# A change to a kernel

A Trainium2 kernel in raw Bass for eight cores. Each change is traced through the code before it is run; then its result is given, and at the end why.

## The inputs

From the reference program:

~~~python
kernel_name = 'mk_sandwich_d1_jaxref_1024_826f98'
def setup_inputs(seed: int = 0):
    np.random.seed(seed)
    _w = jnp.asarray
    def _L0_attn_setup():
        import math
        import jax, jax.numpy as jnp
        import numpy as np
        N_HEAD = 16
        STEP_DIM = 4
        def _make_mask(T):
            m = jnp.tril(jnp.ones((T, T), dtype=jnp.float32))
            cols = jnp.arange(T)
            keep_col = cols % STEP_DIM != STEP_DIM - 1
            return m * keep_col[None, :].astype(jnp.float32)
        key = jax.random.key(seed)
        ks = jax.random.split(key, 9)
        B, T, C = (2, 2048, 1024)
        s = 1.0 / math.sqrt(C)
        return {'x': jax.random.normal(ks[0], (B, T, C), dtype=jnp.float32), 'Wq': jax.random.normal(ks[1], (C, C), dtype=jnp.float32) * s, 'bq': jnp.zeros((C,), dtype=jnp.float32), 'Wk': jax.random.normal(ks[2], (C, C), dtype=jnp.float32) * s, 'bk': jnp.zeros((C,), dtype=jnp.float32), 'Wv': jax.random.normal(ks[3], (C, C), dtype=jnp.float32) * s, 'bv': jnp.zeros((C,), dtype=jnp.float32), 'Wp': jax.random.normal(ks[4], (C, C), dtype=jnp.float32) * s, 'bp': jnp.zeros((C,), dtype=jnp.float32)}
    _L0_attn_in = _L0_attn_setup()
    def _L0_ffn_setup():
        import jax, jax.numpy as jnp
        import numpy as np
        NUM_OPS, B, T, D = (8, 8, 512, 1024)
        key = jax.random.key(seed)
        k1, k2, k3, k4 = jax.random.split(key, 4)
        x = jax.random.normal(k1, (B, T, D), dtype=jnp.float32)
        W = jax.random.normal(k2, (NUM_OPS, D, D), dtype=jnp.float32) * 0.02
        b = jnp.zeros((NUM_OPS, D), dtype=jnp.float32)
        logits = 0.001 * jax.random.normal(k3, (NUM_OPS,), dtype=jnp.float32)
        u = jax.random.uniform(k4, (NUM_OPS,), dtype=jnp.float32, minval=1e-06, maxval=1.0 - 1e-06)
        return {'x': x, 'W': W, 'b': b, 'logits': logits, 'u': u}
    _L0_ffn_in = _L0_ffn_setup()
    _d = {
        "L0_attn_x": _L0_attn_in["x"],
        "L0_attn_Wq": _L0_attn_in["Wq"],
        "L0_attn_bq": _L0_attn_in["bq"],
        "L0_attn_Wk": _L0_attn_in["Wk"],
        "L0_attn_bk": _L0_attn_in["bk"],
        "L0_attn_Wv": _L0_attn_in["Wv"],
        "L0_attn_bv": _L0_attn_in["bv"],
        "L0_attn_Wp": _L0_attn_in["Wp"],
        "L0_attn_bp": _L0_attn_in["bp"],
        "L0_ffn_W": _L0_ffn_in["W"],
        "L0_ffn_b": _L0_ffn_in["b"],
        "L0_ffn_logits": _L0_ffn_in["logits"],
        "L0_ffn_u": _L0_ffn_in["u"],
    }
    _x0 = _d["L0_attn_x"]
    _d["L0_attn_x"] = jax.random.normal(jax.random.fold_in(jax.random.key(seed), 1), (4, 4096, 1024), dtype=_x0.dtype)
    del _x0
    return _d
~~~

## The kernel

This version passes the check below. Parts that the changes do not touch are left out, as marked.

~~~python
import numpy as np
import ml_dtypes
import concourse.bass as bass
import concourse.mybir as mybir
from concourse.bass_utils import run_bass_kernel_spmd
from concourse.bass_core_rust import IndirectOffsetOnAxis
F32 = mybir.dt.float32
BF16 = mybir.dt.bfloat16
I32 = mybir.dt.int32
AF = mybir.ActivationFunctionType
ALU = mybir.AluOpType
AX = mybir.AxisListType
B, T, C, H, D = 4, 4096, 1024, 16, 64
KT = 3072
TQ = 2048
NT = 4
EPS = 1e-5
SBUF_LOW = 2176
SBUF_HIGH = 229368
LOG8 = float(np.log(8.0))
BAND = 86
N0 = [0, 84, 170, 256, 340, 426]
DIAG = [[0], [1], [2, 5], [3, 4]]
def host_masks(r):
    m = np.zeros((128, 6, BAND), dtype=np.float32)
    for j in range(6):
        key = 128 * j + np.arange(128)
        pos = 4 * (key // 3) + key % 3
        query = 2 * (N0[j] + np.arange(BAND)) + r
        m[:, j, :] = pos[:, None] <= query[None, :]
    return np.ascontiguousarray(m.reshape(128, 6 * BAND))
def steps_of(t):
    full = [[(c, 0, 512, 0)] for c in range(6 * t)]
    diag = []
    for js in DIAG:
        off, parts = 0, []
        for j in js:
            parts.append((6 * t + j, N0[j], 512 - N0[j], off))
            off += 512 - N0[j]
        diag.append(parts)
    return full + diag
STEPS = []
FIRST, LAST = [], []
# ... lines 44 to 48 left out
NP = len(STEPS) // 2
BASE = [FIRST[8 * t] for t in range(NT)]
COUNT = [LAST[8 * t + 7] + 1 - FIRST[8 * t] for t in range(NT)]
TAIL = [12, 13, 14, 15]
def masked(s):
    k, parts = STEPS[s]
    return parts[0][0] >= 6 * (k // 8)
def unit_us(u):
    return {"K": 1.32, "Q": 1.73, "V": 1.73, "N": 0.4, "C": 0.2, "O": 1.73, "F": 1.73}[u[0]]
def proj_units(n):
    q = [("Q", n, e) for e in range(8)]
    k0, k1 = [[("K", g, e) for e in range(8)] for g in (2 * n, 2 * n + 1)]
    v0, v1 = [[("V", g, sc, eh) for sc in range(3) for eh in range(2)] for g in (2 * n, 2 * n + 1)]
    k0 = k0[:3] + [("N", "Q", n, 0)] + k0[3:6] + [("N", "Q", n, 1)] + k0[6:]
    v0 = v0[:3] + [("N", "K", 2 * n, 0)] + v0[3:5] + [("N", "K", 2 * n, 1)] + v0[5:]
    v1 = v1[:2] + [("N", "K", 2 * n + 1, 0)] + v1[2:4] + [("N", "K", 2 * n + 1, 1)] + v1[4:] + [("C", n)]
    return q + k0 + v0 + k1 + v1
def lead_units():
    t = [("T", i) for i in range(10)]
    k0, k1 = [[("K", g, e) for e in range(8)] for g in (0, 1)]
    q = [("Q", 0, e) for e in range(8)]
    v = [("V", g, sc, eh) for g in (0, 1) for sc in range(3) for eh in range(2)]
    out = t[:3] + k0[:2] + t[3:4] + k0[2:4] + t[4:5] + k0[4:6] + t[5:6] + k0[6:]
    out += k1[:1] + t[6:7] + k1[1:3] + t[7:8] + k1[3:4] + [("N", "K", 0, 0)] + k1[4:5] + t[8:9] + k1[5:7] + t[9:]
    out += k1[7:] + [("N", "K", 0, 1)] + q[:4] + [("N", "K", 1, 0)] + q[4:] + [("N", "K", 1, 1)]
    out += v[:2] + [("N", "Q", 0, 0)] + v[2:5] + [("N", "Q", 0, 1)] + v[5:8] + [("C", 0)] + v[8:]
    return out
def post_units():
    o = [[("O", s, eh) for eh in range(2)] for s in range(16)]
    f = [[("F", s, eh) for eh in range(2)] for s in range(16)]
    mid = o[0] + o[1]
    for s in range(2, 12):
        mid += o[s] + f[s - 2]
    mid += f[10] + f[11]
    return mid
# ... lines 84 to 96 left out
def whole(u):
    return (u, 0, 8 if u[0] in "KQVOF" else 1)
def step_us(s):
    return sum(w for _, _, w, _ in STEPS[s][1]) / 512
# ... lines 101 to 113 left out
def token_tiles():
    def kv(g):
        return [("kv", 384 * g + 128 * i, g % 2, 128 * i) for i in range(3)]
    def qt(n):
        return [("q", 512 * n + 128 * i, 2, 128 * i) for i in range(4)]
    out = kv(0) + kv(1) + qt(0)
    for n in range(1, 4):
        out += qt(n) + kv(2 * n) + kv(2 * n + 1)
    return out
TILES = token_tiles()
Q_TILE = [6, 10, 20, 30]
KV_TILE = [0, 3, 14, 17, 24, 27, 34, 37]
def make_order():
    ln = {i: 5.0 + 2.7 * i for i in range(10)}
# ... lines 128 to 134 left out
    ln = {i: x - lead_us for i, x in ln.items()}
# ... lines 136 to 168 left out
        elif u[0] in "KQ":
# ... lines 170 to 227 left out
    act.append((-400.0, "warm", 0))
    act.append((ln[9] + 3.0, "gumbel", 0))
    dve.append((ln[9] + 12.0, "select", 0))
    dve.append((ln[39] + 4.4, "ones", 0))
    for m in range(NP):
        for a in range(2):
            x = begin[m] + 0.4 + 1.1 * a
# ... lines 235 to 267 left out
PE_Q, DVE_Q, ACT_Q, POOL_Q, SP_Q = make_order()
def numbers(queue, *kinds):
    out = {}
    for _, kind, key in queue:
        if kind in kinds:
            out[key] = len(out) + 1
    return out
UNITS = [part[0] for _, kind, part in PE_Q if kind == "unit" and part[1] == 0]
UNIT_N = {u: i + 1 for i, u in enumerate(UNITS)}
EVD_N = numbers(DVE_Q, "evict")
EVA_N = numbers(ACT_Q, "evict")
SQ_N = numbers(DVE_Q, "square")
SQUARES = list(SQ_N)
NORM_N = numbers(DVE_Q, "norm")
MASK_N = numbers(POOL_Q, "mask")
ZADD_N = numbers(DVE_Q, "zadd")
FADD_N = numbers(DVE_Q, "fadd")
BROWS = 16
def build_nc():
    nc = bass.Bass("TRN2", target_bir_lowering=False, dynamic_dma_scratch_size=2048)
    xq_d = nc.dram_tensor("xq", [TQ, C], F32, kind="ExternalInput").ap()
    xkv_d = nc.dram_tensor("xkv", [KT, C], F32, kind="ExternalInput").ap()
    wq_d = nc.dram_tensor("wq", [C, C], F32, kind="ExternalInput").ap()
    wk_d = nc.dram_tensor("wk", [C, C], F32, kind="ExternalInput").ap()
    wv_d = nc.dram_tensor("wv", [C, C], F32, kind="ExternalInput").ap()
    wp_d = nc.dram_tensor("wp", [C, C], F32, kind="ExternalInput").ap()
    bq_d = nc.dram_tensor("bq", [128, 8], F32, kind="ExternalInput").ap()
    bk_d = nc.dram_tensor("bk", [128, 8], F32, kind="ExternalInput").ap()
    bv_d = nc.dram_tensor("bv", [1, C], F32, kind="ExternalInput").ap()
    bp_d = nc.dram_tensor("bp", [1, C], F32, kind="ExternalInput").ap()
    wf_d = nc.dram_tensor("wf", [8 * C, C], F32, kind="ExternalInput").ap()
    bf_d = nc.dram_tensor("bf", [8, C], F32, kind="ExternalInput").ap()
    lu_d = nc.dram_tensor("lu", [1, 16], F32, kind="ExternalInput").ap()
    mk_d = nc.dram_tensor("mk", [128, 6 * BAND], F32, kind="ExternalInput").ap()
    out_d = nc.dram_tensor("out", [TQ, C], F32, kind="ExternalOutput").ap()
    zscr_d = nc.dram_tensor("zscr", [32, C], F32, kind="Internal").ap()
# ... lines 304 to 306 left out
    sel_c[64:128, 16:32] = 1.0
    cbf_c = nc.inline_tensor(
        np.concatenate([sel_c, np.full((128, 128), 1.0 / 16.0, dtype=ml_dtypes.bfloat16),
                        np.eye(128, dtype=ml_dtypes.bfloat16)], axis=1), name="c_bf").ap()
    cf = np.zeros((128, 24), dtype=np.float32)
    cf[:, 0:8] = 8 - np.arange(8)[None, :]
    cf[:, 8:16] = 128 * np.arange(8)[None, :] + part[:, None]
# ... lines 314 to 318 left out
    def sb(name, shape, dt):
        size = int(np.prod(shape[1:])) * (2 if dt == BF16 else 4)
        place[name] = top[0]
        top[0] += (size + 31) // 32 * 32
        assert top[0] <= SBUF_HIGH
        return nc.alloc_sbuf_tensor_at(name, shape, dt, offset=place[name])
    def over(name, shape, dt, home, skip=0):
        return nc.alloc_sbuf_tensor_at(name, shape, dt, offset=place[home] + skip)
    Ksb = sb("Ksb", [128, 8, 8, 384], BF16)
    Vsb = sb("Vsb", [128, 24, 1040], BF16)
    QY = sb("QY", [128, NT, 8, 512], BF16)
    wkb = sb("wkb", [128, 8, C], BF16)
    wqb = sb("wqb", [128, 8, C], BF16)
    wvb = sb("wvb", [128, 8, C], BF16)
    Pr = sb("Pr", [128, 4, 2, 512], BF16)
    fmA = sb("fmA", [128, 8, 384], BF16)
    fmB = sb("fmB", [128, 8, 384], BF16)
    yev = [sb(f"yev{i}", [65, C], F32) for i in range(2)]
    zb = sb("zb", [64, C], F32)
    bvb = sb("bvb", [128, C], F32)
    ksq = sb("ksq", [128, 2048], BF16)
    mk = sb("mk_sb", [128, 6, BAND], BF16)
    ln3Tb = sb("ln3Tb", [128, 8, 128], BF16)
    cbf = sb("cbf", [128, 288], BF16)
    cfs = sb("cfs", [128, 24], F32)
    bqc = sb("bqc", [128, 8], F32)
    bkc = sb("bkc", [128, 8], F32)
# ... lines 346 to 354 left out
    prodm = sb("prodm", [128, 8], BF16)
    cc = sb("cc", [128, 8], F32)
    negc = sb("negc", [128, 32], F32)
    zr = sb("zr", [128, 2, 8], F32)
    zi = sb("zi", [128, 2, 8], F32)
    lub = sb("lub", [128, 16], F32)
    gt = sb("gt", [128, 16], F32)
    gsc = sb("gsc", [128, 28], F32)
    gcol = sb("gcol", [128, 8], I32)
    gidx = sb("gidx", [128, 1], I32)
    xs_in = [over(f"xin{i}", [128, C], F32, "Vsb", 18 * 2080 + 4096 * i) for i in range(3)]
    fmQ = over("fmQ", [128, 8, 512], BF16, "Ksb", 6 * 6144)
    xs_lead = xs_in + [over(f"xq{i}", [128, C], F32, "QY", 8192 + 4096 * i) for i in range(6)] + [over("xz", [128, C], F32, "zb")]
    tok = [over(f"tok{i}", [128, C], BF16, "Ksb", 6 * 6144 + 8192 + 2048 * i) for i in range(2)]
# ... lines 369 to 381 left out
    ln3t = [ln3, over("ln3t", [128, C], BF16, "wvb", 8192)]
    fm = [fmA, fmB, fmQ]
    sps = [nc.alloc_psum_tensor(f"sps{i}", [128, 2, 512], F32) for i in range(2)]
    yab = nc.alloc_psum_tensor("yab", [128, 1024], F32)
    pjs = nc.alloc_psum_tensor("pj", [128, 2, 512], F32)
    pj = [pjs[:, i, :] for i in range(2)]
    tail_ps = [pjs[:], sps[0][:], sps[1][:], yab[:].rearrange("p (a f) -> p a f", a=2)]
    def sem(name):
        return nc.alloc_semaphore(name=name)
    s_lead = [sem(f"s_lead{i}") for i in range(10)]
# ... lines 392 to 404 left out
    s_fixed = sem("s_fixed")
# ... lines 406 to 412 left out
    s_apply = sem("s_apply")
    s_unit = sem("s_unit")
    s_evd = sem("s_evd")
# ... lines 416 to 425 left out
    s_mask = sem("s_mask")
    s_pv = sem("s_pv")
    s_ycopy = sem("s_ycopy")
    s_zrow = [sem(f"s_zrow{i}") for i in range(2)]
    s_zinv = sem("s_zinv")
    s_zout = sem("s_zout")
    s_zback = sem("s_zback")
    s_ynorm = sem("s_ynorm")
    s_res = [sem(f"s_res{i}") for i in range(4)]
    s_zadd = sem("s_zadd")
# ... lines 436 to 473 left out
    def evicted(u):
        if u[0] in "KQV":
            return (s_eva, EVA_N[u]) if u in EVA_N else (s_evd, EVD_N[u])
        if u[0] == "N":
            return s_norm, NORM_N[u]
        if u[0] == "C":
            return s_cmax, u[1] + 1
        return (s_zadd, ZADD_N[u[1:]]) if u[0] == "O" else (s_fadd, FADD_N[u[1:]])
    def fm_view(i):
        _, _, slot, col = TILES[i]
        return fm[slot][:, :, col:col + 128]
    def x_of(i):
        return xs_lead[i] if i < 10 else xs_in[i % 3]
    def turn_bank(i):
        return sps[i % 2][:, (i // 2) % 2, :].bitcast(BF16).rearrange("p (c f) -> p c f", c=8)
    def tensor_engine():
        PE = nc.tensor
        def wait_tiles(first, count):
            if first < 10:
                PE.wait_ge(s_feat, first + count)
            else:
                for i in (first + count - 2, first + count - 1):
                    PE.wait_ge(s_fm[i % 2], 16 * (i // 2 - 4))
        def turnin(i):
            PE.wait_ge(s_apply, i + 1)
            if i >= 4:
                PE.wait_ge(s_feat, i - 3)
            for c in range(8):
                mm = PE.transpose(turn_bank(i)[:, c, :], tok[i % 2][:, 128 * c:128 * c + 128], cbf[:, 160:288])
            mm.then_inc(s_turnin, 1)
        def unit(part):
# ... lines 505 to 544 left out
            elif u[0] == "O":
                _, s, eh = u
                t, j = s // 4, s % 4
                if j == 0 and eh == 0 and c0 == 0:
                    PE.wait_ge(s_ynorm, 16 * (t + 1))
                for c in range(c0, c1):
                    if s == 0 and eh == 0 and c % 4 == 0:
                        PE.wait_ge(s_w["wp", c // 4], 16)
# ... lines 553 to 563 left out
            if c1 == whole(u)[2]:
                mm.then_inc(s_unit, 1)
        def qk(m):
            for s in (2 * m, 2 * m + 1):
                k, parts = STEPS[s]
                t, hp = k // 8, k % 8
                if s == 2 * FIRST[8 * t]:
                    qk_ready(t)
                if s >= 2:
                    PE.wait_ge(s_exp, s - 1)
                for c, n0, w, off in parts:
                    g, kc = c // 3, 128 * (c % 3)
                    PE.matmul(sps[s % 2][:, 0, off:off + w], Ksb[0:64, g, hp, kc:kc + 128],
                              QY[0:64, t, hp, n0:n0 + w], start=True, stop=True, tile_position=(0, 0))
                    mm = PE.matmul(sps[s % 2][:, 1, off:off + w], Ksb[64:128, g, hp, kc:kc + 128],
                                   QY[64:128, t, hp, n0:n0 + w], start=True, stop=True, tile_position=(64, 0))
                mm.then_inc(s_qk, 1)
        def qk_ready(t):
            for u in (("K", 2 * t, 7), ("K", 2 * t + 1, 7), ("Q", t, 7)):
                ev_sem, ev_n = evicted(u)
                PE.wait_ge(ev_sem, ev_n)
        def pv(m):
            k, _ = STEPS[2 * m]
            t, hp = k // 8, k % 8
            if m == FIRST[k]:
                if hp == 0:
                    PE.wait_ge(s_evd, EVD_N["V", 2 * t + 1, 2, 1])
                if t == 3 and hp == 0:
                    PE.wait_ge(s_fixed, 4)
                if k > 0:
                    PE.wait_ge(s_ycopy, k)
            for s in (2 * m, 2 * m + 1):
                if masked(s):
                    PE.wait_ge(s_mask, MASK_N[s])
                else:
                    PE.wait_ge(s_exp, s + 1)
                _, parts = STEPS[s]
                for c, n0, w, off in parts:
                    first = s == 2 * FIRST[k]
                    final = s == 2 * LAST[k] + 1 and off + w == 428
                    for hd in range(2):
                        h = 2 * hp + hd
                        mm = PE.matmul(yab[0:65, 512 * hd + n0:512 * hd + n0 + w],
                                       Vsb[:, c, 65 * h:65 * h + 65], Pr[:, s % 4, hd, off:off + w],
                                       start=first, stop=final)
            mm.then_inc(s_pv, 1)
        def tail_begin(s, eh):
            bank = tail_ps[s - 12][:, eh, :]
            PE.matmul(bank, bsel[:], brow[0][:, 512 * eh:512 * eh + 512], start=True, stop=False)
            for c in range(7):
                PE.matmul(bank, QY[:, 3, c, 128 * (s - 12):128 * (s - 11)],
                          wpb[:, c, 512 * eh:512 * eh + 512], start=False, stop=False)
        def tail_end(s, eh):
            PE.matmul(tail_ps[s - 12][:, eh, :], QY[:, 3, 7, 128 * (s - 12):128 * (s - 11)],
                      wpb[:, 7, 512 * eh:512 * eh + 512], start=False, stop=True).then_inc(s_ot, 1)
        def tail_o(s):
            if s == 12:
                PE.wait_ge(s_brow, BROWS)
                PE.wait_ge(s_ynorm, 62)
                for u in UNITS[-2:]:
                    ev_sem, ev_n = evicted(u)
                    PE.wait_ge(ev_sem, ev_n)
            if s == 13:
                PE.wait_ge(s_exp, 2 * NP - 1)
            if s == 14:
                PE.wait_ge(s_exp, 2 * NP)
            if s == 15:
                PE.wait_ge(s_ycopy, 32)
            tail_begin(s, 0)
            if s < 15:
                tail_begin(s, 1)
            else:
                PE.wait_ge(s_ynorm, 64)
                for r in (12, 13, 14):
                    tail_end(r, 0)
                    tail_end(r, 1)
                tail_end(15, 0)
                tail_begin(15, 1)
                tail_end(15, 1)
        def tail_f(s):
            PE.wait_ge(s_turn[s % 2], 16 * (s // 2 + 1))
            for eh in range(2):
                bank = tail_ps[s - 12][:, eh, :]
                PE.matmul(bank, bsel[:], brow[1][:, 512 * eh:512 * eh + 512], start=True, stop=False)
                for c in range(8):
                    mm = PE.matmul(bank, ln3T[s % 2][:, c, :], wfb[:, c, 512 * eh:512 * eh + 512],
                                   start=False, stop=(c == 7))
                mm.then_inc(s_ft, 1)
        PE.wait_ge(s_cbf, 16)
        for _, kind, key in PE_Q:
# ... lines 654 to 658 left out
                qk(key)
            elif kind == "pv":
                pv(key)
            elif kind == "tailo":
                tail_o(key)
            else:
                tail_f(key)
    def vector_engine():
        V = nc.vector
        def stats(i):
            x, st = x_of(i), lnst[:, i % 2, :]
            if i < 10:
                V.wait_ge(s_lead[i], 16)
            else:
                V.wait_ge(s_tok[i % 3], 16 * ((i - 10) // 3 + 1))
            V.bn_stats(out=st[:, 0:6], in_=x[:, 0:512]).then_inc(s_bn, 1)
            V.bn_stats(out=st[:, 6:12], in_=x[:, 512:1024]).then_inc(s_bn, 1)
            V.wait_ge(s_bn, 2 * i + 2)
            V.bn_aggr(out=st[:, 12:14], in_=st[:, 0:12]).then_inc(s_stat, 1)
        def apply(i):
            st = lnst[:, i % 2, :]
            V.wait_ge(s_rstd, i + 1)
            if i >= 12:
                V.wait_ge(s_fm[i % 2], 16 * (i // 2 - 5))
            elif i >= 2:
                V.wait_ge(s_turnin, i - 1)
            V.tensor_scalar(out=tok[i % 2][:], in0=x_of(i)[:], scalar1=st[:, 12:13], scalar2=st[:, 15:16],
                            op0=ALU.subtract, op1=ALU.mult).then_inc(s_apply, 1)
        def evict(u):
            ps = pj[UNIT_N[u] % 2]
            V.wait_ge(s_unit, UNIT_N[u])
            if u[0] == "V":
                _, g, sc, eh = u
                if u == ("V", 0, 0, 0):
                    V.wait_ge(s_bv, 16)
                dst = Vsb[:, 3 * g + sc, :].rearrange("p (h c) -> p h c", c=65)[:, 8 * eh:8 * eh + 8, 0:64]
                V.tensor_tensor(out=dst, in0=ps[:].rearrange("p (h c) -> p h c", c=64),
                                in1=bvb[:, 512 * eh:512 * eh + 512].rearrange("p (h c) -> p h c", c=64),
                                op=ALU.add).then_inc(s_evd, 1)
            elif u[0] == "K":
                _, g, e = u
                V.tensor_scalar(out=Ksb[:, g, e, :], in0=ps[:, 0:384], scalar1=bkc[:, e:e + 1], scalar2=None,
                                op0=ALU.add).then_inc(s_evd, 1)
            else:
                _, t, e = u
                V.tensor_scalar(out=QY[:, t, e, :], in0=ps[:], scalar1=bqc[:, e:e + 1], scalar2=None,
                                op0=ALU.add).then_inc(s_evd, 1)
        def square(u):
            _, what, n, half = u
# ... lines 708 to 711 left out
            if what == "K":
                src = Ksb[:, n, 4 * half:4 * half + 4, :].rearrange("p e f -> p (e f)")
                V.tensor_tensor(out=ksq[:, 0:1536], in0=src, in1=src, op=ALU.mult).then_inc(s_sq, 1)
            else:
                src = QY[:, n, 4 * half:4 * half + 4, :].rearrange("p e f -> p (e f)")
                V.tensor_tensor(out=ksq[:], in0=src, in1=src, op=ALU.mult).then_inc(s_sq, 1)
        def norm(u):
            _, what, n, half = u
            ps = pj[UNIT_N[u] % 2]
            V.wait_ge(s_unit, UNIT_N[u])
            if what == "K":
                V.reduce_max(out=nkm[:, half, n:n + 1], in_=ps[:, 0:384], axis=AX.X).then_inc(s_norm, 1)
            else:
                V.reduce_max(out=nqm[:, half:half + 1], in_=ps[:], axis=AX.X).then_inc(s_norm, 1)
        def bound(n):
            V.wait_ge(s_norm, max(NORM_N["N", "K", 2 * n + 1, 1], NORM_N["N", "Q", n, 1]))
            V.reduce_max(out=dgt[:, 0:2], in_=nkm[:, :, 0:2 * n + 2], axis=AX.X).then_inc(s_bnd, 1)
            V.wait_ge(s_bnd, 4 * n + 1)
            V.tensor_tensor(out=dgt[:, 2:4], in0=dgt[:, 0:2], in1=nqm[:], op=ALU.mult).then_inc(s_bnd, 1)
            V.wait_ge(s_bnd, 4 * n + 2)
            for h in range(2):
                V.tensor_scalar(out=prodm[:, 4 * h:4 * h + 4], in0=cfs[:, 16 + 4 * h:20 + 4 * h],
                                scalar1=dgt[:, 2 + h:3 + h], scalar2=None, op0=ALU.mult).then_inc(s_bnd, 1)
        def cmax(n):
            V.wait_ge(s_unit, UNIT_N["C", n])
            V.tensor_scalar(out=cc[:], in0=pj[UNIT_N["C", n] % 2][:, 0:8], scalar1=1e-12, scalar2=None,
                            op0=ALU.max).then_inc(s_cmax, 1)
        def negate(n):
            V.wait_ge(s_croot, n + 1)
            V.tensor_scalar(out=negc[:, 8 * n:8 * n + 8], in0=cc[:], scalar1=0.5, scalar2=-1.0,
                            op0=ALU.add, op1=ALU.mult).then_inc(s_negc, 1)
        def select():
            V.wait_ge(s_gum, 2)
            V.tensor_tensor(out=gsc[:, 0:8], in0=lub[:, 0:8], in1=gt[:, 8:16], op=ALU.subtract).then_inc(s_sel, 1)
            V.wait_ge(s_sel, 1)
            V.reduce_max(out=gsc[:, 8:9], in_=gsc[:, 0:8], axis=AX.X).then_inc(s_sel, 1)
            V.wait_ge(s_sel, 2)
            V.tensor_scalar(out=gsc[:, 9:17], in0=gsc[:, 0:8], scalar1=gsc[:, 8:9], scalar2=None,
                            op0=ALU.is_ge).then_inc(s_sel, 1)
            V.wait_ge(s_sel, 3)
            V.tensor_tensor(out=gsc[:, 0:8], in0=gsc[:, 9:17], in1=cfs[:, 0:8], op=ALU.mult).then_inc(s_sel, 1)
            V.wait_ge(s_sel, 4)
            V.reduce_max(out=gsc[:, 17:18], in_=gsc[:, 0:8], axis=AX.X).then_inc(s_sel, 1)
            V.wait_ge(s_sel, 5)
            V.tensor_scalar(out=gsc[:, 18:19], in0=gsc[:, 17:18], scalar1=-1024.0, scalar2=8192.0,
                            op0=ALU.mult, op1=ALU.add).then_inc(s_sel, 1)
            V.tensor_scalar(out=gidx[:], in0=gsc[:, 17:18], scalar1=-1.0, scalar2=8.0,
                            op0=ALU.mult, op1=ALU.add).then_inc(s_sel, 1)
            V.wait_ge(s_sel, 6)
            V.tensor_scalar(out=gcol[:], in0=cfs[:, 8:16], scalar1=gsc[:, 18:19], scalar2=None,
                            op0=ALU.add).then_inc(s_sel, 1)
        def ycopy(k):
            V.wait_ge(s_pv, LAST[k] + 1)
            if k >= 2:
                V.wait_ge(s_ynorm, 2 * k - 2)
            V.tensor_copy(out=yev[k % 2][:], in_=yab[0:65, :]).then_inc(s_ycopy, 1)
        def zinv(k):
            V.wait_ge(s_zrow[k % 2], 16 * (k // 2 + 1))
            V.reciprocal(out=zi[:, k % 2, :], in_=zr[:, k % 2, :]).then_inc(s_zinv, 1)
        def ynorm(k):
            t, hp = k // 8, k % 8
            V.wait_ge(s_zback, 16 * (k + 1))
            V.tensor_tensor(out=QY[0:64, t, hp, :], in0=yev[k % 2][0:64, 0:512], in1=zb[:, 0:512],
                            op=ALU.mult).then_inc(s_ynorm, 1)
            V.tensor_tensor(out=QY[64:128, t, hp, :], in0=yev[k % 2][0:64, 512:1024], in1=zb[:, 512:1024],
                            op=ALU.mult).then_inc(s_ynorm, 1)
        def zadd(key):
            s, eh = key
            u = ("O", s, eh)
            if u == ("O", 0, 0):
                V.wait_ge(s_bp, 16)
            V.wait_ge(s_unit, UNIT_N[u])
            if s > 0:
                V.wait_ge(s_x1, 2 * s - 1)
                V.wait_ge(s_zbn, 2 * s - 1 + eh)
            V.tensor_tensor(out=zf[:, 512 * eh:512 * eh + 512], in0=pj[UNIT_N[u] % 2][:],
                            in1=bpb[:, 512 * eh:512 * eh + 512], op=ALU.add).then_inc(s_zadd, 1)
        def zstat(s):
            st = zst[:, s % 2, :]
            for eh in range(2):
                V.wait_ge(s_zadd, ZADD_N[s, eh])
                V.bn_stats(out=st[:, 6 * eh:6 * eh + 6], in_=zf[:, 512 * eh:512 * eh + 512]).then_inc(s_zbn, 1)
            V.wait_ge(s_zbn, 2 * s + 2)
            V.bn_aggr(out=st[:, 12:14], in_=st[:, 0:12]).then_inc(s_zstat, 1)
        def x1(s):
# ... lines 797 to 799 left out
            V.scalar_tensor_tensor(out=xr[s % 4][:], in0=zf[:], scalar=st[:, 15:16], in1=xr[s % 4][:],
                                   op0=ALU.mult, op1=ALU.add).then_inc(s_x1, 1)
            V.tensor_tensor(out=sml[:, s % 4, 0:1], in0=st[:, 12:13], in1=st[:, 15:16], op=ALU.mult).then_inc(s_x1, 1)
            V.wait_ge(s_x1, 2 * s + 1)
# ... lines 804 to 807 left out
        def layer3(s):
            xt = xst[:, s % 2, :]
            V.wait_ge(s_xroot, s + 1)
            if s > 0:
                V.wait_ge(s_turn[(s - 1) % 2], 16 * ((s - 1) // 2 + 1))
            V.tensor_scalar(out=ln3[:], in0=xr[s % 4][:], scalar1=xt[:, 12:13], scalar2=xt[:, 15:16],
                            op0=ALU.subtract, op1=ALU.mult).then_inc(s_ln3, 1)
        def fadd(key):
            s, eh = key
            u = ("F", s, eh)
            if u == ("F", 0, 0):
                V.wait_ge(s_bf, 16)
            V.wait_ge(s_unit, UNIT_N[u])
            if s > 0:
                V.wait_ge(s_fin, 2 * s - 1)
            V.tensor_tensor(out=ff[:, 512 * eh:512 * eh + 512], in0=pj[UNIT_N[u] % 2][:],
                            in1=bfb[:, 512 * eh:512 * eh + 512], op=ALU.add).then_inc(s_fadd, 1)
        def fstat(s):
            st = fst[:, s % 2, :]
            for eh in range(2):
                V.wait_ge(s_fadd, FADD_N[s, eh])
                V.bn_stats(out=st[:, 6 * eh:6 * eh + 6], in_=ff[:, 512 * eh:512 * eh + 512]).then_inc(s_fbn, 1)
            V.wait_ge(s_fbn, 2 * s + 2)
            V.bn_aggr(out=st[:, 12:14], in_=st[:, 0:12]).then_inc(s_fstat, 1)
# ... lines 832 to 841 left out
        def tail_z(s):
            j = s - 12
            for eh in range(2):
                V.wait_ge(s_ot, 2 * j + eh + 1)
                V.bn_stats(out=tst[:, j, 6 * eh:6 * eh + 6], in_=tail_ps[j][:, eh, :]).then_inc(s_tzbn, 1)
            V.wait_ge(s_tzbn, 2 * j + 2)
            V.bn_aggr(out=tst[:, j, 12:14], in_=tst[:, j, 0:12]).then_inc(s_tzst, 1)
        def tail_x(s):
# ... lines 850 to 862 left out
            V.tensor_scalar(out=st[:, 49:50], in0=st[:, 28:29], scalar1=-1.0, scalar2=None,
                            op0=ALU.mult).then_inc(s_txst, 1)
        def tail_fs(s):
            j = s - 12
            for eh in range(2):
                V.wait_ge(s_ft, 2 * j + eh + 1)
                V.bn_stats(out=tst[:, j, 32 + 6 * eh:38 + 6 * eh], in_=tail_ps[j][:, eh, :]).then_inc(s_tfbn, 1)
            V.wait_ge(s_tfbn, 2 * j + 2)
            V.bn_aggr(out=tst[:, j, 44:46], in_=tst[:, j, 32:44]).then_inc(s_tfst, 1)
        def tail_last(s):
            j, x = s - 12, xr[s % 4]
            V.wait_ge(s_tfroot, 3 * j + 1)
            for eh in range(2):
                half = x[:, 512 * eh:512 * eh + 512]
                V.scalar_tensor_tensor(out=half, in0=tail_ps[j][:, eh, :], scalar=tst[:, j, 47:48], in1=half,
                                       op0=ALU.mult, op1=ALU.add).then_inc(s_tfin, 1)
        for _, kind, key in DVE_Q:
            if kind == "fixed":
                V.memset(cst[:, 0:1], EPS).then_inc(s_fixed, 1)
                V.memset(cst[:, 1:2], -LOG8).then_inc(s_fixed, 1)
                V.memset(Vsb[:, 0:18, :].rearrange("p t (h c) -> p (t h) c", c=65)[:, :, 64:65],
                         1.0).then_inc(s_fixed, 1)
            elif kind == "ones":
                V.wait_ge(s_apply, 40)
                V.memset(Vsb[:, 18:24, :].rearrange("p t (h c) -> p (t h) c", c=65)[:, :, 64:65],
                         1.0).then_inc(s_fixed, 1)
            elif kind == "select":
                V.wait_ge(s_const, 48)
                select()
# ... lines 892 to 935 left out
    def scalar_engine():
        A = nc.scalar
        def rstd(i):
            st = lnst[:, i % 2, :]
            A.wait_ge(s_stat, i + 1)
            A.activation(out=st[:, 14:15], in_=st[:, 13:14], func=AF.Ln, bias=cst[:, 0:1],
                         scale=1.0).then_inc(s_logv, 1)
            A.wait_ge(s_logv, i + 1)
            A.activation(out=st[:, 15:16], in_=st[:, 14:15], func=AF.Exp, scale=-0.5).then_inc(s_rstd, 1)
        def feature(i):
            A.wait_ge(s_turnin, i + 1)
            A.activation(out=fm_view(i), in_=turn_bank(i), func=AF.Copy).then_inc(s_feat, 1)
        def zroot(s):
            st = zst[:, s % 2, :]
            A.wait_ge(s_zstat, s + 1)
            A.activation(out=st[:, 14:15], in_=st[:, 13:14], func=AF.Ln, bias=cst[:, 0:1],
                         scale=1.0).then_inc(s_zlog, 1)
            A.wait_ge(s_zlog, s + 1)
            A.activation(out=st[:, 15:16], in_=st[:, 14:15], func=AF.Exp, scale=-0.5).then_inc(s_zroot, 1)
        def x1root(s):
            st = xst[:, s % 2, :]
            A.wait_ge(s_xstat, s + 1)
            A.activation(out=st[:, 14:15], in_=st[:, 13:14], func=AF.Ln, bias=cst[:, 0:1],
                         scale=1.0).then_inc(s_xlog, 1)
            A.wait_ge(s_xlog, s + 1)
            A.activation(out=st[:, 15:16], in_=st[:, 14:15], func=AF.Exp, scale=-0.5).then_inc(s_xroot, 1)
        def froot(s):
            st = fst[:, s % 2, :]
            A.wait_ge(s_fstat, s + 1)
            A.activation(out=st[:, 14:15], in_=st[:, 13:14], func=AF.Ln, bias=cst[:, 0:1],
                         scale=1.0).then_inc(s_flog, 1)
            A.wait_ge(s_flog, s + 1)
            A.activation(out=st[:, 15:16], in_=st[:, 14:15], func=AF.Exp, scale=-0.5).then_inc(s_froot, 1)
# ... lines 969 to 981 left out
        def croot(n):
            A.wait_ge(s_cmax, n + 1)
            A.activation(out=cc[:], in_=cc[:], func=AF.Ln).then_inc(s_clog, 1)
            A.wait_ge(s_clog, n + 1)
            A.activation(out=cc[:], in_=cc[:], func=AF.Exp, scale=0.5, bias=cst[:, 1:2]).then_inc(s_croot, 1)
# ... lines 987 to 996 left out
        def tail_zroot(s):
            st = tst[:, s - 12, :]
            A.wait_ge(s_tzst, s - 11)
            A.activation(out=st[:, 14:15], in_=st[:, 13:14], func=AF.Ln, bias=cst[:, 0:1],
                         scale=1.0).then_inc(s_tzlog, 1)
            A.wait_ge(s_tzlog, s - 11)
            A.activation(out=st[:, 15:16], in_=st[:, 14:15], func=AF.Exp, scale=-0.5).then_inc(s_tzroot, 1)
# ... lines 1004 to 1032 left out
        def tail_out(s):
            j, x = s - 12, xr[s % 4]
            A.wait_ge(s_tfroot, 3 * j + 3)
            for eh in range(2):
                half = x[:, 512 * eh:512 * eh + 512]
                A.wait_ge(s_tfin, 2 * j + eh + 1)
                A.activation(out=half, in_=half, func=AF.Identity, bias=tst[:, j, 52:53],
                             scale=1.0).then_inc(s_tdone, 1)
        for _, kind, key in ACT_Q:
            if kind == "warm":
                A.wait_ge(s_fixed, 2)
                A.activation(out=gt[:, 0:1], in_=cst[:, 0:1], func=AF.Ln).then_inc(s_warm, 1)
            elif kind == "feature":
# ... lines 1046 to 1064 left out
            elif kind == "froot":
                froot(key)
            elif kind == "zrow":
                A.wait_ge(s_ycopy, key + 1)
                A.dma_start(out=zr[:, key % 2, :], in_=yev[key % 2][64:65, :]).then_inc(s_zrow[key % 2], 16)
            elif kind == "zout":
                A.wait_ge(s_zinv, key + 1)
                A.dma_start(out=zscr_d[key].rearrange("(p f) -> p f", p=128),
                            in_=zi[:, key % 2, :]).then_inc(s_zout, 16)
            elif kind == "zback":
                A.wait_ge(s_zout, 16 * (key + 1))
                A.wait_ge(s_ynorm, 2 * key)
                A.dma_start(out=zb[:], in_=zscr_d[key].partition_broadcast(64)).then_inc(s_zback, 16)
            elif kind == "tailzroot":
                tail_zroot(key)
            elif kind == "tailln":
# ... lines 1081 to 1085 left out
    def pool_engine():
        G = nc.gpsimd
        def load(name, dst, src, h):
            G.dma_start(out=dst[:, :, 512 * h:512 * h + 512],
                        in_=src[:, 512 * h:512 * h + 512].rearrange("(c p) f -> p c f", p=128)
                        ).then_inc(s_w[name, h], 16)
        def mask(s):
            k, parts = STEPS[s]
            G.wait_ge(s_exp, s + 1)
            for i, (c, _, _, off) in enumerate(parts):
                j = c - 6 * (k // 8)
                view = Pr[:, s % 4, :, off:off + BAND]
                op = G.tensor_tensor(out=view, in0=view, in1=mk[:, j:j + 1, :].broadcast_to([128, 2, BAND]),
                                     op=ALU.mult)
            op.then_inc(s_mask, 1)
        def load_rows(name, dst, src, h):
            G.dma_start(out=dst[:, 4 * h:4 * h + 4, :],
                        in_=src[512 * h:512 * h + 512, :].rearrange("(c p) f -> p c f", p=128)
                        ).then_inc(s_w[name, h], 16)
# ... lines 1105 to 1124 left out
        def bias_select():
            G.wait_ge(s_brow, 12)
            G.memset(bsel[:], 0.0).then_inc(s_brow, 1)
            for i, p in enumerate((0, 32, 64)):
                G.wait_ge(s_brow, 13 + i)
                G.memset(bsel[p:p + 1, :], 1.0).then_inc(s_brow, 1)
            G.wait_ge(s_brow, BROWS)
        for _, kind, key in POOL_Q:
# ... lines 1133 to 1165 left out
    def sync_engine():
        S = nc.sync
        def token(i):
# ... lines 1169 to 1176 left out
            else:
                if i == 10:
                    S.wait_ge(s_w["wq", 1], 16)
                S.wait_ge(s_apply, i - 2 if i >= 13 else i % 3 + 1)
                S.dma_start(out=x_of(i)[:], in_=src[row:row + 128, :]).then_inc(s_tok[i % 3], 16)
        def feature(i):
            what, row, slot, _ = TILES[i]
            S.wait_ge(s_apply, i + 1)
            if what == "q" and row >= 512:
                S.wait_ge(s_unit, UNIT_N["Q", row // 512 - 1, 7])
            if what == "kv" and row >= 768:
                S.wait_ge(s_unit, UNIT_N["V", row // 384 - 2, 2, 1])
            S.dma_start(out=fm_view(i), in_=tok[i % 2][:], transpose=True).then_inc(s_fm[i % 2], 16)
        for _, kind, key in SP_Q:
            if kind == "token":
                token(key)
            elif kind == "consts" and key == 0:
                S.dma_start(out=cbf[:], in_=cbf_c).then_inc(s_cbf, 16)
            elif kind == "consts":
                S.dma_start(out=lub[:], in_=lu_d[0].partition_broadcast(128)).then_inc(s_lu, 16)
                S.dma_start(out=cfs[:], in_=cf_c).then_inc(s_const, 16)
                S.dma_start(out=bqc[:], in_=bq_d).then_inc(s_const, 16)
                S.dma_start(out=bkc[:], in_=bk_d).then_inc(s_const, 16)
                S.dma_start(out=bvb[:], in_=bv_d[0].partition_broadcast(128)).then_inc(s_bv, 16)
            elif kind == "feature":
                feature(key)
            elif kind == "zrow":
                S.wait_ge(s_ycopy, key + 1)
                S.dma_start(out=zr[:, key % 2, :], in_=yev[key % 2][64:65, :]).then_inc(s_zrow[key % 2], 16)
            elif kind == "zout":
                S.wait_ge(s_zinv, key + 1)
                S.dma_start(out=zscr_d[key].rearrange("(p f) -> p f", p=128),
                            in_=zi[:, key % 2, :]).then_inc(s_zout, 16)
            elif kind == "zback":
                S.wait_ge(s_zout, 16 * (key + 1))
                if key > 0:
                    S.wait_ge(s_ynorm, 2 * key)
                S.dma_start(out=zb[:], in_=zscr_d[key].partition_broadcast(64)).then_inc(s_zback, 16)
            elif kind == "biases":
                S.wait_ge(s_unit, UNIT_N["V", 7, 2, 1])
                S.dma_start(out=bpb[:], in_=bp_d[0].partition_broadcast(128)).then_inc(s_bp, 16)
            elif kind == "resid":
                if key == 0:
# ... lines 1220 to 1223 left out
            elif kind == "turn":
# ... lines 1225 to 1232 left out
                staged = ln3 if key < 12 else ln3t[key % 2]
                S.dma_start(out=ln3T[key % 2][:], in_=staged[:], transpose=True).then_inc(s_turn[key % 2], 16)
            elif kind == "tailstore":
                for eh in range(2):
# ... lines 1237 to 1250 left out
_NC_CACHE = {}
def _get_nc():
    if "nc" not in _NC_CACHE:
        _NC_CACHE["nc"] = build_nc()
    return _NC_CACHE["nc"]
# ... lines 1256 to 1296 left out
~~~

## The check

Each version is built for the chip and then run in the instruction-level simulator with its race detector on. The run must end, and the outputs must be finite and agree with the reference within bounds. A version can fail by a data race, a semaphore race, a deadlock, NaN or inf, wrong values, a read of memory that it has not written, or a refusal by the build. The simulator fills memory that was never written with NaN and refuses most reads of bytes that still belong to an earlier tile.

## Change 1, to the kernel above

~~~diff
--- before.py
+++ after.py
@@ -228,7 +228,6 @@
     act.append((-400.0, "warm", 0))
     act.append((ln[9] + 3.0, "gumbel", 0))
     dve.append((ln[9] + 12.0, "select", 0))
-    dve.append((ln[39] + 4.4, "ones", 0))
     for m in range(NP):
         for a in range(2):
             x = begin[m] + 0.4 + 1.1 * a
@@ -307,7 +306,8 @@
     sel_c[64:128, 16:32] = 1.0
     cbf_c = nc.inline_tensor(
         np.concatenate([sel_c, np.full((128, 128), 1.0 / 16.0, dtype=ml_dtypes.bfloat16),
-                        np.eye(128, dtype=ml_dtypes.bfloat16)], axis=1), name="c_bf").ap()
+                        np.eye(128, dtype=ml_dtypes.bfloat16), np.ones((128, 32), dtype=ml_dtypes.bfloat16),
+                        np.zeros((128, 32), dtype=ml_dtypes.bfloat16)], axis=1), name="c_bf").ap()
     cf = np.zeros((128, 24), dtype=np.float32)
     cf[:, 0:8] = 8 - np.arange(8)[None, :]
     cf[:, 8:16] = 128 * np.arange(8)[None, :] + part[:, None]
@@ -325,7 +325,7 @@
     def over(name, shape, dt, home, skip=0):
         return nc.alloc_sbuf_tensor_at(name, shape, dt, offset=place[home] + skip)
     Ksb = sb("Ksb", [128, 8, 8, 384], BF16)
-    Vsb = sb("Vsb", [128, 24, 1040], BF16)
+    Vsb = sb("Vsb", [128, 24, C], BF16)
     QY = sb("QY", [128, NT, 8, 512], BF16)
     wkb = sb("wkb", [128, 8, C], BF16)
     wqb = sb("wqb", [128, 8, C], BF16)
@@ -333,13 +333,14 @@
     Pr = sb("Pr", [128, 4, 2, 512], BF16)
     fmA = sb("fmA", [128, 8, 384], BF16)
     fmB = sb("fmB", [128, 8, 384], BF16)
-    yev = [sb(f"yev{i}", [65, C], F32) for i in range(2)]
-    zb = sb("zb", [64, C], F32)
+    yev = sb("yev", [128, 2, 512], F32)
+    zev = sb("zev", [128, 2, 512], F32)
+    zb = sb("zb", [128, 2, 512], F32)
     bvb = sb("bvb", [128, C], F32)
     ksq = sb("ksq", [128, 2048], BF16)
     mk = sb("mk_sb", [128, 6, BAND], BF16)
     ln3Tb = sb("ln3Tb", [128, 8, 128], BF16)
-    cbf = sb("cbf", [128, 288], BF16)
+    cbf = sb("cbf", [128, 352], BF16)
     cfs = sb("cfs", [128, 24], F32)
     bqc = sb("bqc", [128, 8], F32)
     bkc = sb("bkc", [128, 8], F32)
@@ -355,14 +356,14 @@
     prodm = sb("prodm", [128, 8], BF16)
     cc = sb("cc", [128, 8], F32)
     negc = sb("negc", [128, 32], F32)
-    zr = sb("zr", [128, 2, 8], F32)
-    zi = sb("zi", [128, 2, 8], F32)
+    zr = sb("zr", [64, 2, 2, 16], F32)
+    zi = sb("zi", [64, 2, 2, 16], F32)
     lub = sb("lub", [128, 16], F32)
     gt = sb("gt", [128, 16], F32)
     gsc = sb("gsc", [128, 28], F32)
     gcol = sb("gcol", [128, 8], I32)
     gidx = sb("gidx", [128, 1], I32)
-    xs_in = [over(f"xin{i}", [128, C], F32, "Vsb", 18 * 2080 + 4096 * i) for i in range(3)]
+    xs_in = [over(f"xin{i}", [128, C], F32, "Vsb", 18 * 2048 + 4096 * i) for i in range(3)]
     fmQ = over("fmQ", [128, 8, 512], BF16, "Ksb", 6 * 6144)
     xs_lead = xs_in + [over(f"xq{i}", [128, C], F32, "QY", 8192 + 4096 * i) for i in range(6)] + [over("xz", [128, C], F32, "zb")]
     tok = [over(f"tok{i}", [128, C], BF16, "Ksb", 6 * 6144 + 8192 + 2048 * i) for i in range(2)]
@@ -382,10 +383,11 @@
     ln3t = [ln3, over("ln3t", [128, C], BF16, "wvb", 8192)]
     fm = [fmA, fmB, fmQ]
     sps = [nc.alloc_psum_tensor(f"sps{i}", [128, 2, 512], F32) for i in range(2)]
-    yab = nc.alloc_psum_tensor("yab", [128, 1024], F32)
+    yzs = nc.alloc_psum_tensor("yz", [128, 2, 512], F32)
+    yps, zps = yzs[:, 0, :], yzs[:, 1, :]
     pjs = nc.alloc_psum_tensor("pj", [128, 2, 512], F32)
     pj = [pjs[:, i, :] for i in range(2)]
-    tail_ps = [pjs[:], sps[0][:], sps[1][:], yab[:].rearrange("p (a f) -> p a f", a=2)]
+    tail_ps = [pjs[:], sps[0][:], sps[1][:], yzs[:]]
     def sem(name):
         return nc.alloc_semaphore(name=name)
     s_lead = [sem(f"s_lead{i}") for i in range(10)]
@@ -426,10 +428,12 @@
     s_mask = sem("s_mask")
     s_pv = sem("s_pv")
     s_ycopy = sem("s_ycopy")
+    s_zcopy = sem("s_zcopy")
+    s_zsum = sem("s_zsum")
     s_zrow = [sem(f"s_zrow{i}") for i in range(2)]
     s_zinv = sem("s_zinv")
     s_zout = sem("s_zout")
-    s_zback = sem("s_zback")
+    s_zback = [sem(f"s_zback{i}") for i in range(2)]
     s_ynorm = sem("s_ynorm")
     s_res = [sem(f"s_res{i}") for i in range(4)]
     s_zadd = sem("s_zadd")
@@ -546,7 +550,7 @@
                 _, s, eh = u
                 t, j = s // 4, s % 4
                 if j == 0 and eh == 0 and c0 == 0:
-                    PE.wait_ge(s_ynorm, 16 * (t + 1))
+                    PE.wait_ge(s_ynorm, 8 * (t + 1))
                 for c in range(c0, c1):
                     if s == 0 and eh == 0 and c % 4 == 0:
                         PE.wait_ge(s_w["wp", c // 4], 16)
@@ -588,8 +592,6 @@
             if m == FIRST[k]:
                 if hp == 0:
                     PE.wait_ge(s_evd, EVD_N["V", 2 * t + 1, 2, 1])
-                if t == 3 and hp == 0:
-                    PE.wait_ge(s_fixed, 4)
                 if k > 0:
                     PE.wait_ge(s_ycopy, k)
             for s in (2 * m, 2 * m + 1):
@@ -603,9 +605,26 @@
                     final = s == 2 * LAST[k] + 1 and off + w == 428
                     for hd in range(2):
                         h = 2 * hp + hd
-                        mm = PE.matmul(yab[0:65, 512 * hd + n0:512 * hd + n0 + w],
-                                       Vsb[:, c, 65 * h:65 * h + 65], Pr[:, s % 4, hd, off:off + w],
-                                       start=first, stop=final)
+                        for half in range(2):
+                            j = 64 * hd + 32 * half
+                            PE.matmul(yps[j:j + 32, n0:n0 + w], Vsb[:, c, 64 * h + 32 * half:64 * h + 32 * half + 32],
+                                      Pr[:, s % 4, hd, off:off + w], start=first, stop=final, tile_position=(0, j))
+        def rowsum(m):
+            k, _ = STEPS[2 * m]
+            first, final = m == FIRST[k], m == LAST[k]
+            if first and k > 0:
+                PE.wait_ge(s_zcopy, k)
+            if first and k < 8:
+                for hd in range(2):
+                    PE.matmul(zps[64 + 32 * hd:96 + 32 * hd, :], cbf[:, 320:352], Pr[:, 2 * m % 4, hd, :],
+                              start=True, stop=False, tile_position=(0, 64 + 32 * hd))
+            for i in range(len(STEPS[2 * m][1])):
+                for a in range(2):
+                    _, n0, w, off = STEPS[2 * m + a][1][i]
+                    for hd in range(2):
+                        j = 32 * (2 * a + hd)
+                        mm = PE.matmul(zps[j:j + 32, n0:n0 + w], cbf[:, 288:320], Pr[:, (2 * m + a) % 4, hd, off:off + w],
+                                       start=first and not (a == 1 and k < 8), stop=final and off > 0, tile_position=(0, j))
             mm.then_inc(s_pv, 1)
         def tail_begin(s, eh):
             bank = tail_ps[s - 12][:, eh, :]
@@ -619,7 +638,7 @@
         def tail_o(s):
             if s == 12:
                 PE.wait_ge(s_brow, BROWS)
-                PE.wait_ge(s_ynorm, 62)
+                PE.wait_ge(s_ynorm, 31)
                 for u in UNITS[-2:]:
                     ev_sem, ev_n = evicted(u)
                     PE.wait_ge(ev_sem, ev_n)
@@ -629,11 +648,12 @@
                 PE.wait_ge(s_exp, 2 * NP)
             if s == 15:
                 PE.wait_ge(s_ycopy, 32)
+                PE.wait_ge(s_zcopy, 32)
             tail_begin(s, 0)
             if s < 15:
                 tail_begin(s, 1)
             else:
-                PE.wait_ge(s_ynorm, 64)
+                PE.wait_ge(s_ynorm, 32)
                 for r in (12, 13, 14):
                     tail_end(r, 0)
                     tail_end(r, 1)
@@ -663,6 +683,7 @@
                 tail_o(key)
             else:
                 tail_f(key)
+                rowsum(key)
     def vector_engine():
         V = nc.vector
         def stats(i):
@@ -691,10 +712,8 @@
                 _, g, sc, eh = u
                 if u == ("V", 0, 0, 0):
                     V.wait_ge(s_bv, 16)
-                dst = Vsb[:, 3 * g + sc, :].rearrange("p (h c) -> p h c", c=65)[:, 8 * eh:8 * eh + 8, 0:64]
-                V.tensor_tensor(out=dst, in0=ps[:].rearrange("p (h c) -> p h c", c=64),
-                                in1=bvb[:, 512 * eh:512 * eh + 512].rearrange("p (h c) -> p h c", c=64),
-                                op=ALU.add).then_inc(s_evd, 1)
+                V.tensor_tensor(out=Vsb[:, 3 * g + sc, 512 * eh:512 * eh + 512], in0=ps[:],
+                                in1=bvb[:, 512 * eh:512 * eh + 512], op=ALU.add).then_inc(s_evd, 1)
             elif u[0] == "K":
                 _, g, e = u
                 V.tensor_scalar(out=Ksb[:, g, e, :], in0=ps[:, 0:384], scalar1=bkc[:, e:e + 1], scalar2=None,
@@ -763,17 +782,19 @@
         def ycopy(k):
             V.wait_ge(s_pv, LAST[k] + 1)
             if k >= 2:
-                V.wait_ge(s_ynorm, 2 * k - 2)
-            V.tensor_copy(out=yev[k % 2][:], in_=yab[0:65, :]).then_inc(s_ycopy, 1)
+                V.wait_ge(s_ynorm, k - 1)
+            V.tensor_copy(out=yev[:, k % 2, :], in_=yps[:]).then_inc(s_ycopy, 1)
+            V.tensor_copy(out=zev[:, k % 2, :], in_=zps[:]).then_inc(s_zcopy, 1)
         def zinv(k):
-            V.wait_ge(s_zrow[k % 2], 16 * (k // 2 + 1))
-            V.reciprocal(out=zi[:, k % 2, :], in_=zr[:, k % 2, :]).then_inc(s_zinv, 1)
+            V.wait_ge(s_zrow[k % 2], 32 * (k // 2 + 1))
+            V.tensor_tensor(out=zi[:, k % 2, 0, :], in0=zr[:, k % 2, 0, :], in1=zr[:, k % 2, 1, :],
+                            op=ALU.add).then_inc(s_zsum, 1)
+            V.wait_ge(s_zsum, k + 1)
+            V.reciprocal(out=zi[:, k % 2, 1, :], in_=zi[:, k % 2, 0, :]).then_inc(s_zinv, 1)
         def ynorm(k):
             t, hp = k // 8, k % 8
-            V.wait_ge(s_zback, 16 * (k + 1))
-            V.tensor_tensor(out=QY[0:64, t, hp, :], in0=yev[k % 2][0:64, 0:512], in1=zb[:, 0:512],
-                            op=ALU.mult).then_inc(s_ynorm, 1)
-            V.tensor_tensor(out=QY[64:128, t, hp, :], in0=yev[k % 2][0:64, 512:1024], in1=zb[:, 512:1024],
+            V.wait_ge(s_zback[k % 2], 32 * (k // 2 + 1))
+            V.tensor_tensor(out=QY[:, t, hp, :], in0=yev[:, k % 2, :], in1=zb[:, k % 2, :],
                             op=ALU.mult).then_inc(s_ynorm, 1)
         def zadd(key):
             s, eh = key
@@ -880,12 +901,6 @@
             if kind == "fixed":
                 V.memset(cst[:, 0:1], EPS).then_inc(s_fixed, 1)
                 V.memset(cst[:, 1:2], -LOG8).then_inc(s_fixed, 1)
-                V.memset(Vsb[:, 0:18, :].rearrange("p t (h c) -> p (t h) c", c=65)[:, :, 64:65],
-                         1.0).then_inc(s_fixed, 1)
-            elif kind == "ones":
-                V.wait_ge(s_apply, 40)
-                V.memset(Vsb[:, 18:24, :].rearrange("p t (h c) -> p (t h) c", c=65)[:, :, 64:65],
-                         1.0).then_inc(s_fixed, 1)
             elif kind == "select":
                 V.wait_ge(s_const, 48)
                 select()
@@ -1065,16 +1080,21 @@
             elif kind == "froot":
                 froot(key)
             elif kind == "zrow":
-                A.wait_ge(s_ycopy, key + 1)
-                A.dma_start(out=zr[:, key % 2, :], in_=yev[key % 2][64:65, :]).then_inc(s_zrow[key % 2], 16)
+                A.wait_ge(s_zcopy, key + 1)
+                for a in range(2):
+                    A.dma_start(out=zr[:, key % 2, a, :], in_=zev[64 * a:64 * a + 64:32, key % 2, :]
+                                ).then_inc(s_zrow[key % 2], 16)
             elif kind == "zout":
                 A.wait_ge(s_zinv, key + 1)
-                A.dma_start(out=zscr_d[key].rearrange("(p f) -> p f", p=128),
-                            in_=zi[:, key % 2, :]).then_inc(s_zout, 16)
+                A.dma_start(out=zscr_d[key].rearrange("(p f) -> p f", p=64),
+                            in_=zi[:, key % 2, 1, :]).then_inc(s_zout, 16)
             elif kind == "zback":
                 A.wait_ge(s_zout, 16 * (key + 1))
-                A.wait_ge(s_ynorm, 2 * key)
-                A.dma_start(out=zb[:], in_=zscr_d[key].partition_broadcast(64)).then_inc(s_zback, 16)
+                A.wait_ge(s_ynorm, key - 1)
+                for hd in range(2):
+                    A.dma_start(out=zb[64 * hd:64 * hd + 64, key % 2, :],
+                                in_=zscr_d[key, 512 * hd:512 * hd + 512].partition_broadcast(64)
+                                ).then_inc(s_zback[key % 2], 16)
             elif kind == "tailzroot":
                 tail_zroot(key)
             elif kind == "tailln":
@@ -1201,17 +1221,22 @@
             elif kind == "feature":
                 feature(key)
             elif kind == "zrow":
-                S.wait_ge(s_ycopy, key + 1)
-                S.dma_start(out=zr[:, key % 2, :], in_=yev[key % 2][64:65, :]).then_inc(s_zrow[key % 2], 16)
+                S.wait_ge(s_zcopy, key + 1)
+                for a in range(2):
+                    S.dma_start(out=zr[:, key % 2, a, :], in_=zev[64 * a:64 * a + 64:32, key % 2, :]
+                                ).then_inc(s_zrow[key % 2], 16)
             elif kind == "zout":
                 S.wait_ge(s_zinv, key + 1)
-                S.dma_start(out=zscr_d[key].rearrange("(p f) -> p f", p=128),
-                            in_=zi[:, key % 2, :]).then_inc(s_zout, 16)
+                S.dma_start(out=zscr_d[key].rearrange("(p f) -> p f", p=64),
+                            in_=zi[:, key % 2, 1, :]).then_inc(s_zout, 16)
             elif kind == "zback":
                 S.wait_ge(s_zout, 16 * (key + 1))
-                if key > 0:
-                    S.wait_ge(s_ynorm, 2 * key)
-                S.dma_start(out=zb[:], in_=zscr_d[key].partition_broadcast(64)).then_inc(s_zback, 16)
+                if key > 1:
+                    S.wait_ge(s_ynorm, key - 1)
+                for hd in range(2):
+                    S.dma_start(out=zb[64 * hd:64 * hd + 64, key % 2, :],
+                                in_=zscr_d[key, 512 * hd:512 * hd + 512].partition_broadcast(64)
+                                ).then_inc(s_zback[key % 2], 16)
             elif kind == "biases":
                 S.wait_ge(s_unit, UNIT_N["V", 7, 2, 1])
                 S.dma_start(out=bpb[:], in_=bp_d[0].partition_broadcast(128)).then_inc(s_bp, 16)
~~~

### Trace

1. The diff, hunk by hunk.
 - make_order: the DVE queue loses its `"ones"` entry.
 - `cbf_c` gains 32 columns of ones and 32 of zeros; `cbf` goes from 288 to 352 columns.
 - `Vsb` rows go from 1040 to 1024 elements; `xs_in` skips `18 * 2048`.
 - `yev` becomes [128, 2, 512], `zev` is new, `zb` becomes [128, 2, 512].
 - `zr` and `zi` become [64, 2, 2, 16].
 - PSUM `yab` becomes `yzs` with views `yps` and `zps`; `tail_ps[3]` follows.
 - New `s_zcopy`, `s_zsum`; `s_zback` becomes two semaphores.
 - Waits on `s_ynorm` halve (16 to 8 per tile group, 62 to 31, 64 to 32).
 - `pv` loses the `s_fixed` wait and gets four 32-column matmuls; a new `rowsum(m)` follows it.
 - `tail_o(15)` also waits on `s_zcopy`.
 - The PE loop gains one line, `rowsum(key)`.
 - DVE: V eviction, `ycopy`, `zinv`, `ynorm` and the memsets change.
 - ACT and SP: `zrow`, `zout`, `zback` change.

2. Space. `Vsb` goes from 49920 to 49152 bytes per partition, 768 less. `yev` was two 4096-byte tensors; `yev` plus `zev` is 8192. `zb` stays 4096, so `xz` over it still fits. `cbf` grows by 128 bytes; `zr` and `zi` by 192 each. The sum is a decrease, so the limit is not approached.

3. The constants. `cbf` holds 32 columns of selection, 128 of 1/16, 128 of identity (160:288), ones at 288:320, zeros at 320:352. `rowsum` reads exactly those slices, and `PE.wait_ge(s_cbf, 16)` precedes the whole PE loop.

4. The ones column. `Vsb` no longer has the 65th column per head. Are the removed increments of `s_fixed` still awaited? The printed waits are `A.wait_ge(s_fixed, 2)`, met by the two `cst` memsets, and the removed wait for 4. No printed wait needs 3 or 4.

5. `pv` layout. For head `hd` and `half`, `j` is 0, 32, 64, 96, and `Vsb[:, c, 64h+32*half : +32]` goes to `yps[j:j+32]` with `tile_position=(0, j)`. The Trainium skill's tensor-engine page requires the column position to match the output's start partition at 0/32/64/96; it does. K is 128 rows, so the row position is 0. The first step of k=0 covers columns 0:512 in every quadrant with `start=True`, and each quadrant has its own bits, so the four groups do not clear one another.

6. `rowsum` arithmetic, for t=0, m=0. Steps 0 and 1 are (0, 0, 512, 0) and (1, 84, 428, 0). The `a=1` quadrants 64 and 96 are first filled by a zeros matmul over all 512 columns with `start=True`, then `start=first and not (a == 1 and k < 8)` gives False, so columns 0:84 hold zero. `a=0` starts with the full-width write. At a last pair, steps hold chunks 2,5 and 3,4; `off > 0` picks the second part, ending at 428. The body is sound where it is called for the right `m`.

7. Where does `s_pv` get its increments? In the old code the tail of `pv` was `mm.then_inc(s_pv, 1)`. The diff places `def rowsum(m):` between the matmul loop of `pv` and that line, so the line now closes `rowsum`. The `pv` body ends at its `PE.matmul(yps[...])` and raises nothing. So `s_pv` advances only through `rowsum`.

8. Who calls `rowsum`? The hunk reads `else:` / `tail_f(key)` / `+ rowsum(key)` / `def vector_engine():`. The added line is indented under the `else`, after `elif kind == "tailo"`. The `pv` branch still reads `elif kind == "pv":` / `pv(key)`, alone. The lines 654 to 658 just before `qk(key)` are left out, but the hunk changes none of them, and `rowsum` is a new name, so no unchanged line can call it. So `rowsum` runs only behind `tail_f`, with the row tile as key, and never for m = 0, 1, 2 in the main sequence.

9. Trace of the first head pair. `pv` for k=0 issues its matmuls and leaves `s_pv` at 0. On the DVE, `ycopy(0)` opens with `V.wait_ge(s_pv, LAST[0] + 1)`, at least 1. It is not met. Then `s_ycopy` and `s_zcopy` stay at 0. On the PE, the first `pv` of k=1 executes `if k > 0: PE.wait_ge(s_ycopy, k)`, which is `s_ycopy >= 1`. That waits for the DVE.

10. Can anything break the cycle? The only other increments of `s_pv` sit behind `tail_f` in the same in-order PE queue. `tail_f` comes after the tail output units: it waits on `s_turn`, fed by the layer-3 work, which needs the attention result; `tail_o(12)` itself needs `s_ynorm >= 31`. `s_ynorm` needs `s_zback`, which needs `s_zout`, `s_zinv`, `s_zrow`, and first `s_zcopy >= 1` from `ycopy(0)`. So every route returns to `s_pv`. How `exp` orders its reuse of `Pr` is left out (line range in the scalar engine), and does not matter to this cycle.

11. The remaining places, briefly. `zinv` waits `32 * (k // 2 + 1)` on a per-parity semaphore with two DMAs of 16, consistent. `zr` takes 64x16 from `zev[64*a : 64*a+64 : 32]`, 2x512, equal counts, partitions 64a and 64a+32, one per head. `ynorm` reads `zb` on matching partitions with one write and one increment, matching the halved counts. `ycopy` is DVE reading PSUM, legal. For `zback` at k, `s_ynorm >= k - 1` frees slot k%2, used by k-2. None of these is reached in the run.

12. Could another failure come before the stall? The new operands satisfy the partition and bank rules above, and the lead phase uses unchanged orderings on buffers of the same bytes: `xs_in` covers chunks 18 to 23 as before. Nothing printed gives a race or refusal earlier. The fault of steps 7 to 10 does not depend on the schedule: the DVE and the PE wait on each other from the first head pair, so the forecast is a hang.

Verdict before the run: it deadlocks (chance of passing: 2 in 100).

### Result

The version deadlocked.

~~~text
DeadlockException: Deadlock detected!
simulate(): machine quiescent with 5 timeline(s) still parked — deadlock:
  Core 0: ACT waits for PE, PE waits for ACT.
  Core 0: ACT is stuck at I-7836 (EventSemaphore, just before kernel.py:1010): s_pv (Sem162) is 0 and must be >= 1. PE I-6008 (Matmult, kernel.py:626) would add 1, but comes 5337 instructions after I-671, where PE is stuck; 3 more instructions would add to it.
  Core 0: PE is stuck at I-671 (EventSemaphore, just before kernel.py:531): s_eva (Sem151) is 28 and must be >= 29. ACT I-7842 (Activation, kernel.py:995) would add 1, but comes 6 instructions after I-7836, where ACT is stuck; 43 more instructions would add to it.
  Core 0: DVE is stuck at I-6327 (EventSemaphore, just before kernel.py:706): s_rstd (Sem147) is 18 and must be >= 19. ACT I-7846 (Activation, kernel.py:959) would add 1, but comes 10 instructions after I-7836, where ACT is stuck; 21 more instructions would add to it.
  Core 0: SP is stuck at I-9975 (EventSemaphore, just before kernel.py:1209): s_apply (Sem148) is 18 and must be >= 19. DVE I-6329 (TensorScalarPtr, kernel.py:706) would add 1, but comes 2 instructions after I-6327, where DVE is stuck; 21 more instructions would add to it.
  Core 0: PL is stuck at I-9539 (EventSemaphore, just before kernel.py:1118): s_exp (Sem160) is 4 and must be >= 5. ACT I-7837 (Activation, kernel.py:1010) would add 1, but comes 1 instruction after I-7836, where ACT is stuck; 411 more instructions would add to it.
~~~

## Trying a fix

Steps 7 and 8 found it: ACT's wait for `s_pv` >= 1 stands at 0, and the PE's I-6008 plus "3 more" are the four `rowsum` calls behind `tail_f`. The repair must run `rowsum(key)` after every `pv(key)` and nowhere else.

~~~diff
--- before.py
+++ after.py
@@ -680,9 +680,9 @@
             elif kind == "pv":
                 pv(key)
+                rowsum(key)
             elif kind == "tailo":
                 tail_o(key)
             else:
                 tail_f(key)
-                rowsum(key)
     def vector_engine():
         V = nc.vector
~~~

Each pair now raises `s_pv` once, after its output and row-sum matmuls, so `ycopy`, `zinv` and `ynorm` can follow and `Pr` is released only after both readers. The tail no longer writes row sums over its banks. No memory or count is added. The risk is that the normalisation path and the resized `Vsb`, which the hang hid, run for the first time beside left-out overlays; their printed counts agree, so a pass is likely. Chance of passing: 87 in 100.

The patched version passed the check.

The pass bears out the cause and shows no second fault behind the hang; nothing was run on a chip. The patch cures it: row sums are computed per pair, with no wait added and no part of the change given up. One correction to the forecast, "run for the first time": `s_apply` at 18 shows that `xin` tiles at the new `Vsb` offset had already been read before the hang. The release of `Pr` rests on a left-out wait.

## Why change 1 failed

An in-order engine raises a semaphore only through instructions it reaches, so an increment must not stand in its queue behind work that needs it. Before the change `mm.then_inc(s_pv, 1)` closed `pv` itself, and every `pv(key)` dispatch carried it. `Pr` has four slots (`s % 4`), so ACT's wait likely guards slot reuse. A chip would hang too: the Trainium skill's hang page names unsatisfiable semaphore waits as a cause.

The trace in hindsight. The forecast of a hang was right. Steps 7 and 8 decided it. The root cause is right, but the pair of engines is not.

Step 12, "the DVE and the PE wait on each other": the message names ACT and PE. DVE is parked on `s_rstd`, 18 of 19, behind ACT.

Step 10 set aside the reuse of `Pr` by `exp` as left out; that gate is likely the wait ACT met. Step 9's `ycopy` and `s_ycopy` waits are real code, but neither is where its engine parked. Step 6's step order rests partly on left-out lines. The pass of the patched version bears out step 11's counts, which the hang had kept from running.

To carry over. When a change splits a function and its closing increment moves into the new one, check that the new function is called often enough for every wait on that semaphore and ahead of any work in its own queue that depends on such a wait, and trace which engines wait on it.
